# A change to a kernel

A Trainium2 kernel in Tile. Each change is traced through the code before it is run; then its result is given, and at the end why.

## The inputs

From the reference program:

~~~python
kernel_name = 'mk_decoder_preln_d1_seqx_r4_360aa9'
~~~

The reference program's inputs, by name, type and shape:

~~~text
x: float32 [8, 112, 512]
ctx_2048: float32 [8, 375, 512]
L0_attn_Wqkv_w: float32 [1536, 512]
L0_attn_Wqkv_b: float32 [1536]
L0_xattn_ln_w: float32 [512]
L0_xattn_ln_b: float32 [512]
L0_xattn_wq: float32 [2048, 512]
L0_xattn_wq_scale: float32 []
L0_xattn_q_in_scale: float32 [512]
L0_xattn_wqx: float32 [2048, 512]
L0_xattn_wqx_scale: float32 []
L0_xattn_qx_in_scale: float32 [512]
L0_xattn_wk: float32 [1024, 512]
L0_xattn_wk_scale: float32 []
L0_xattn_k_in_scale: float32 [512]
L0_xattn_wv: float32 [1024, 512]
L0_xattn_wv_scale: float32 []
L0_xattn_v_in_scale: float32 [512]
L0_xattn_w_kv_x: float32 [2048, 512]
L0_xattn_qln_w: float32 [128]
L0_xattn_qln_b: float32 [128]
L0_xattn_kln_w: float32 [128]
L0_xattn_kln_b: float32 [128]
L0_xattn_qxln_w: float32 [128]
L0_xattn_qxln_b: float32 [128]
L0_xattn_kxln_w: float32 [128]
L0_xattn_kxln_b: float32 [128]
L0_xattn_wproj: float32 [512, 4096]
L0_xattn_proj_w_scale: float32 []
L0_xattn_proj_in_scale: float32 []
L0_xattn_proj_smooth: float32 [4096]
L0_ffn_w_gate_up: float32 [4096, 512]
L0_ffn_w_proj: float32 [512, 2048]
~~~

## The kernel

This version passes the check below. Parts that the changes do not touch are left out, as marked.

~~~python
from contextlib import ExitStack
import ml_dtypes
import numpy as np
import concourse.bass as bass
import concourse.tile as tile
from concourse import mybir
from concourse._compat import with_exitstack
from concourse.masks import make_causal_mask, make_identity
F32 = mybir.dt.float32
F32R = mybir.dt.float32r
BF = mybir.dt.bfloat16
U16 = mybir.dt.uint16
AF = mybir.ActivationFunctionType
ALU = mybir.AluOpType
AX = mybir.AxisListType
P = 128
B, S, H = 8, 112, 512
HB = B // 2
SH = HB * S
KC = H // P
NT = B * S // P
SC, NJ, CJ = 375, 3, 125
LN_EPS = 1e-5
RMS_EPS = float(2.0**-23)
FF = 2048
CLIP = float(np.float32(ml_dtypes.bfloat16(1e-8)))
ISD = float(P) ** -0.5
V_QKB, V_LNW, V_LNB, V_INS, V_HLN, V_SM, V_SC = 0, 8, 12, 16, 32, 40, 72
NV = 78
# ... lines 30 to 43 left out
):
    nc = tc.nc
    const = ctx.enter_context(tc.tile_pool(name="const", bufs=1))
    xpool = ctx.enter_context(tc.tile_pool(name="x", bufs=1))
    small = ctx.enter_context(tc.tile_pool(name="small", bufs=4))
    psum = ctx.enter_context(tc.tile_pool(name="psum", bufs=4, space=bass.MemoryType.PSUM))
    dram = ctx.enter_context(tc.tile_pool(name="dram", bufs=1, space=bass.MemoryType.DRAM))
    attention = ctx.enter_context(ExitStack())
    q1 = attention.enter_context(tc.tile_pool(name="q1", bufs=1))
    w2 = attention.enter_context(tc.tile_pool(name="w2", bufs=2))
    own = attention.enter_context(ExitStack())
    q3 = own.enter_context(tc.tile_pool(name="q3", bufs=1))
    count = [0]
    def uid(s):
        count[0] += 1
        return f"{s}_{count[0]}"
    def ps():
        return psum.tile([P, 512], F32, tag="ps", name=uid("ps"))
    def pa():
        return psum.tile([P, 512], F32, tag="pa", name=uid("pa"))
    def sm(what, n, bufs=None):
        return small.tile([P, n], F32, tag=f"{what}{n}", name=uid(what), bufs=bufs)
    xs = []
    for t in range(NT):
        xs.append(xpool.tile([P, H], F32, tag=f"x{t}", name=f"x{t}"))
    def load_x(t):
        nc.sync.dma_start(out=xs[t], in_=x[t * P : (t + 1) * P, :])
    for t in range(4):
        load_x(t)
    vec = const.tile([P, NV], F32, tag="vec", name="vec")
    nc.sync.dma_start(out=vec, in_=vecs)
    ident = const.tile([P, P], F32, tag="ident", name="ident")
    make_identity(nc, ident)
    mask = const.tile([S, S], F32, tag="mask", name="mask")
    make_causal_mask(nc, mask, -10000.0)
    expo = const.tile([P, 16], F32, tag="expo", name="expo")
    nc.gpsimd.memset(expo, -0.5)
    ones1 = const.tile([P, 1], F32, tag="ones1", name="ones1")
    nc.gpsimd.memset(ones1, 1.0)
    gones = const.tile([P, P], BF, tag="gones", name="gones")
# ... lines 84 to 86 left out
    rins = const.tile([P, 16], F32, tag="rins", name="rins")
    nc.vector.reciprocal(rins, vec[:, V_INS : V_INS + 16])
    lnw = const.tile([P, 16], F32, tag="lnw", name="lnw")
    lnb = const.tile([P, 16], F32, tag="lnb", name="lnb")
# ... lines 91 to 94 left out
    rsm = const.tile([P, 32], F32, tag="rsm", name="rsm")
    nc.vector.reciprocal(rsm, vec[:, V_SM : V_SM + 32])
    nc.vector.tensor_scalar_mul(rsm[:, 0:16], rsm[:, 0:16], vec[:, V_SC + 2 : V_SC + 3])
    psc = const.tile([P, 1], F32, tag="psc", name="psc")
    nc.vector.tensor_mul(psc, vec[:, V_SC + 5 : V_SC + 6], vec[:, V_SC + 4 : V_SC + 5])
    epsc = const.tile([P, 4], F32, tag="epsc", name="epsc")
# ... lines 101 to 103 left out
    sgn = const.tile([P, 4], F32, tag="sgn", name="sgn")
    nc.vector.tensor_scalar(sgn, vec[:, V_SC : V_SC + 4], 0.0, 2.0, ALU.is_ge, ALU.mult)
    nc.vector.tensor_scalar_add(sgn, sgn, -1.0)
    hln = const.tile([P, 8], F32, tag="hln", name="hln")
# ... lines 108 to 113 left out
    def col(i):
        return vec[:, i : i + 1]
    def hcol(i):
        return hln[:, i : i + 1]
    def power(dst):
        rows, n = dst.shape
        nc.gpsimd.tensor_tensor(dst, dst, expo[:rows, :n], ALU.pow)
    def pieces(t):
        cut = S - 16 * t
        return (t, slice(16 * t, S), slice(0, cut)), (t + 1, slice(0, P - cut), slice(cut, P))
    def batch_pieces(b):
        return [(t, c, r) for t in (b - 1, b) if 0 <= t < NT for i, r, c in pieces(t) if i == b]
    def norm_stats(src, twice=False):
        st = sm("bst", 6)
        nc.vector.bn_stats(st, src)
        mv = sm("lmv", 2, 8)
        nc.vector.bn_aggr(mv, st)
        r = sm("lr", 1, 8)
        if twice:
            nc.gpsimd.tensor_scalar(r, mv[:, 1:2], 1.0 + LN_EPS, LN_EPS**2, ALU.mult, ALU.add)
        else:
            nc.gpsimd.tensor_scalar_add(r, mv[:, 1:2], LN_EPS)
        power(r)
        return mv, r
    def norm_apply(dst, src, mv, r):
        nc.vector.tensor_scalar(dst, src, mv[:, 0:1], r, ALU.subtract, ALU.mult)
    class Heads:
        def __init__(self, what, rows, n):
            self.what, self.rows, self.n, self.at = what, rows, n, 0
            self.mv = small.tile([P, n, 2], F32, tag=what + "mv", name=uid("mv"))
        def stats(self, *parts):
            for a in parts:
                st = sm("bst", 6)
                nc.vector.bn_stats(st[: self.rows], a)
                nc.vector.bn_aggr(self.mv[: self.rows, self.at, :], st[: self.rows])
                self.at += 1
        def powers(self, groups):
            rows, at = self.rows, 0
            self.r = sm(self.what + "r", self.n)
            for m, eps in groups:
                eps = eps if isinstance(eps, float) else eps[:rows]
                cut = slice(at, at + m)
                nc.gpsimd.tensor_scalar_add(self.r[:rows, cut], self.mv[:rows, cut, 1], eps)
                at += m
            power(self.r[:rows])
        def offsets(self):
            rows = self.rows
            self.nm = sm(self.what + "nm", self.n)
            nc.vector.scalar_tensor_tensor(
                self.nm[:rows], self.mv[:rows, :, 0], -1.0, self.r[:rows], ALU.mult, ALU.mult
            )
        def normalise(self, dst, src, i):
            rows = self.rows
            nc.scalar.activation(
                dst, src, AF.Identity, bias=self.nm[:rows, i : i + 1], scale=self.r[:rows, i : i + 1]
            )
    def round_a(y16, n, pool=None, bufs=2):
        pool = pool or w2
        big = pool.tile([P, n], BF, tag="f8m", name=uid("big"), bufs=bufs)
        nc.scalar.activation(big, y16, AF.Abs, scale=2.0**20)
        nc.vector.tensor_scalar(y16, y16, 448.0, -448.0, ALU.min, ALU.max)
        nc.vector.tensor_scalar(big, big, 448.0 * 2.0**20, 1.5 * 2.0**14, ALU.min, ALU.max)
        t = pool.tile([P, n], F32, tag="f8t", name=uid("f8t"), bufs=bufs)
        nc.gpsimd.tensor_tensor(t, y16, big, ALU.add)
        return t, big
    raws, split = {}, {}
    hlpool, hlkv, wpool = [], [], []
    queue = [(0, what, k) for k in range(KC) for what in (0, 1)]
    for s in range(8):
        queue += [(s, 2, k) for k in range(KC)]
        if s < 3:
            queue += [(s + 1, 1, 0), (s + 1, 1, 1), (s + 1, 0, 0), (s + 1, 0, 1)]
            queue += [(s + 1, 0, 2), (s + 1, 0, 3), (s + 1, 1, 2), (s + 1, 1, 3)]
        elif s < 7:
            queue += [(s + 1, 0, k) for k in range(KC)]
    def load_raw():
        if queue:
            s, what, k = queue.pop(0)
            w = wpool[0].tile([P, 512], F32, tag="w", name=uid("w"))
            nc.sync.dma_start(out=w, in_=wattn[s, what, :, k, :])
            raws[s, what, k] = w
    def split_chunk(s, what, k):
        w = raws.pop((s, what, k))
        pool = hlkv[0] if what == 1 else hlpool[0]
        hi = pool.tile([P, 512], F32R, tag="hl", name=uid("hi"))
        lo = pool.tile([P, 512], F32R, tag="hl", name=uid("lo"))
        if what == 2:
            nc.scalar.copy(hi, w)
            nc.gpsimd.tensor_tensor(lo, w, hi.bitcast(F32), ALU.subtract)
        else:
            if what == 0:
                cuts = [(slice(0, 512), 0 if s < 4 else 3)]
            else:
                cuts = [(slice(0, 256), 1), (slice(256, 512), 2)]
            for cut, m in cuts:
                c = col(V_INS + 4 * m + k)
                nc.scalar.activation(hi[:, cut], w[:, cut], AF.Copy, scale=c)
                nc.vector.scalar_tensor_tensor(
                    lo[:, cut], w[:, cut], c, hi[:, cut].bitcast(F32), ALU.mult, ALU.subtract
                )
        split[s, what, k] = hi, lo
        load_raw()
    HALVES = [(h % 32 + 16) % 32 for h in range(32)]
    gap = ExitStack()
    s0 = gap.enter_context(tc.tile_pool(name="s0", bufs=2))
    xq = [q3.tile([P, KC, B * S], F32R, tag=f"xq{m}", name=f"xq{m}") for m in range(3)]
    xq.append(q1.tile([P, KC, B * S], BF, tag="xq3", name="xq3"))
    normed_x, stats_x = {}, {}
    def normed_stats(t):
        stats_x[t] = norm_stats(xs[t], True)
    def normed_apply(t):
        h = s0.tile([P, H], F32, tag="h", name=uid("h"), bufs=4)
        norm_apply(h, xs[t], *stats_x.pop(t))
        normed_x[t] = h
    qtiles = [(half, k, m) for half in range(2) for k in range(KC) for m in range(4)]
    QT = (range(0, 3), range(3, NT))
    qstate = {}
    def quantise_turn(half, k):
        tp = ps()
        for i, t in enumerate(QT[half]):
            nc.tensor.transpose(
                tp[:, i * P : (i + 1) * P], normed_x[t][:, k * P : (k + 1) * P], ident
            )
        qstate["tp", half, k] = tp
    def quantise(n):
        for _ in range(n):
            t = qstate["next"] = qstate.get("next", -1) + 1
            if t < len(qtiles):
                half, k, m = qtiles[t]
                w = P * len(QT[half])
                if m == 0:
                    if ("tp", half, k) not in qstate:
                        quantise_turn(half, k)
                    qstate["ln"] = qstate.pop(("tp", half, k))[:, :w]
                elif m == 2 and k < KC - 1:
                    quantise_turn(half, k + 1)
                y = qstate["y", t] = s0.tile([P, w], BF, tag="y", name=uid("y"), bufs=3)
                at = slice(4 * m + k, 4 * m + k + 1)
                nc.scalar.activation(
                    y, qstate["ln"], AF.Identity, bias=lnb[:, at], scale=lnw[:, at]
                )
            if 0 <= t - 1 < len(qtiles):
                y = qstate.pop(("y", t - 1))
                qstate["r", t - 1] = round_a(y, y.shape[1], s0, 3)
            if 0 <= t - 3 < len(qtiles):
                half, k, m = qtiles[t - 3]
                tokens = slice(QT[half][0] * P, (QT[half][-1] + 1) * P)
                nc.vector.tensor_tensor(
                    xq[m][:, k, tokens], *qstate.pop(("r", t - 3)), ALU.subtract
                )
    with ExitStack() as st:
        a1 = st.enter_context(tc.tile_pool(name="a1", bufs=1, side="right"))
        first = ExitStack()
        a0 = first.enter_context(tc.tile_pool(name="a0", bufs=2, side="right"))
        def load_qkv(src, pool, bufs):
            ws = []
            for k in range(KC):
                w = pool.tile([P, 512], F32, tag="w", name=uid("w"), bufs=bufs)
                nc.sync.dma_start(out=w, in_=src[:, k, :])
                ws.append(w)
            return ws
        w_qk = [load_qkv(wqkv[i], a0, 8) for i in range(2)]
        tab = a1.tile([P, 4, S], F32, tag="tab", name="tab")
        nc.sync.dma_start(out=tab, in_=rope)
        for t in range(4, NT):
            load_x(t)
        w_v = load_qkv(wqkv[2], a1, 4)
        vb = a1.tile([S, H], F32, tag="vb", name="vb")
        nc.sync.dma_start(out=vb, in_=vbias.partition_broadcast(S))
        hT = a1.tile([P, KC, B * S], F32, tag="hT", name="hT")
        lns, hs = {}, {}
        def ln_apply(t):
            h = s0.tile([P, H], F32, tag="h", name=uid("h"), bufs=4)
            norm_apply(h, xs[t], *lns.pop(t))
            hs[t] = h
        def transposed(tiles):
            n, tps = len(tiles) * P, [ps() for _ in range(KC)]
            for i, t in enumerate(tiles):
                for k in range(KC):
                    nc.tensor.transpose(
                        tps[k][:, i * P : (i + 1) * P], hs[t][:, k * P : (k + 1) * P], ident
                    )
            for k in range(KC):
                nc.scalar.copy(hT[:, k, tiles[0] * P : tiles[0] * P + n], tps[k][:, :n])
        qk = {}
        def project_qk(half, oc):
            pq = pa()
            for k in range(KC):
                nc.tensor.matmul(
                    pq[:, :SH],
                    lhsT=w_qk[oc // 4][k][:, (oc % 4) * P : (oc % 4 + 1) * P],
                    rhs=hT[:, k, half * SH : (half + 1) * SH],
                    start=(k == 0),
                    stop=(k == KC - 1),
                )
            qb = a0.tile([P, HB, S], F32, tag="qb", name=uid("qb"))
            nc.scalar.activation(
                qb.rearrange("p b s -> p (b s)"), pq[:, :SH], AF.Identity, bias=col(V_QKB + oc)
            )
            sw = a0.tile([P, HB, S], F32, tag="sw", name=uid("sw"))
            nc.vector.stream_shuffle(
                sw.rearrange("p b s -> p (b s)"), qb.rearrange("p b s -> p (b s)"), HALVES
            )
            t = 2 * (oc // 4)
            c = tab[:, t : t + 1, :].to_broadcast([P, HB, S])
            s = tab[:, t + 1 : t + 2, :].to_broadcast([P, HB, S])
            d = a1.tile([P, HB, S], F32, tag=f"qk{half}_{oc}", name=f"qk{half}_{oc}")
            nc.gpsimd.tensor_tensor(qb, qb, c, ALU.mult)
            nc.vector.tensor_tensor(sw, sw, s, ALU.mult)
            nc.gpsimd.tensor_tensor(d, qb, sw, ALU.add)
            qk[half, oc] = d
        def values(b):
            pv = ps()
            for k in range(KC):
                nc.tensor.matmul(
                    pv[:S, :],
                    lhsT=hT[:, k, b * S : (b + 1) * S],
                    rhs=w_v[k],
                    start=(k == 0),
                    stop=(k == KC - 1),
                )
            v = a2.tile([S, 16, 33], F32, tag="v", name=uid("v"), bufs=3)
            nc.gpsimd.memset(v[:, :, 32:33], 1.0)
            nc.vector.tensor_tensor(
                v[:, :, 0:32],
                pv[:S, :].rearrange("p (h d) -> p h d", d=32),
                vb.rearrange("p (h d) -> p h d", d=32),
                ALU.add,
            )
            return v
        def scores(b):
            half, i = divmod(b, HB)
            banks = [pa() for _ in range(4)]
            for oc in range(4):
                for r in range(4):
                    rows = slice(32 * r, 32 * r + 32)
                    nc.tensor.matmul(
                        banks[r][:S, oc * S : (oc + 1) * S],
                        lhsT=qk[half, oc][rows, i, :],
                        rhs=qk[half, 4 + oc][rows, i, :],
                        start=True,
                        stop=True,
                    )
            return banks
        def softmaxed(banks):
            ps_ = []
            for r in range(4):
                p = a2.tile([S, 4, S], F32, tag="p", name=uid("p"), bufs=5)
                nc.vector.tensor_tensor(
                    p,
                    banks[r][:S, :SH].rearrange("p (h t) -> p h t", t=S),
                    mask.rearrange("p (o t) -> p o t", o=1).to_broadcast([S, 4, S]),
                    ALU.add,
                )
                nm = sm("amx", 4)
                nc.vector.tensor_reduce(nm[:S], p, AX.X, ALU.max, negate=True)
                nc.gpsimd.tensor_tensor(
                    p, p, nm[:S].rearrange("p (h o) -> p h o", o=1).to_broadcast([S, 4, S]), ALU.add
                )
                nc.scalar.activation(p, p, AF.Exp)
                ps_.append(p)
            return ps_
        def turned(ps_):
            pts = []
            for r in range(4):
                tp = ps()
                for oc in range(4):
                    nc.tensor.transpose(
                        tp[:S, oc * S : (oc + 1) * S], ps_[r][:, oc, :], ident[:S, :S]
                    )
                pt = a2.tile([S, 4, S], F32, tag="pt", name=uid("pt"), bufs=4)
                nc.scalar.copy(pt, tp[:S, :SH].rearrange("p (h t) -> p h t", t=S))
                pts.append(pt)
            return pts
        ots = {}
        def attended(b, v, pts):
            o = a2.tile([S, 16, 32], F32, tag="o", name=uid("o"))
            for g in range(2):
                po = ps()
                for j in range(8):
                    h = 8 * g + j
                    nc.tensor.matmul(
                        po[:S, 33 * j : 33 * j + 33],
                        lhsT=pts[h % 4][:, h // 4, :],
                        rhs=v[:, h, :],
                        start=True,
                        stop=True,
                    )
                po3 = po[:S, : 8 * 33].rearrange("p (h d) -> p h d", d=33)
                ri = sm("ari", 8)
                ri3 = ri[:S].rearrange("p (h o) -> p h o", o=1)
                nc.vector.reciprocal(ri3, po3[:, :, 32:33])
                nc.vector.tensor_tensor(
                    o[:, 8 * g : 8 * g + 8, :], po3[:, :, 0:32], ri3.to_broadcast([S, 8, 32]), ALU.mult
                )
            for t, rows, cut in batch_pieces(b):
                if t not in ots:
                    ots[t] = a2.tile([P, H], F32, tag="ot", name=uid("ot"))
                nc.sync.dma_start(out=ots[t][rows, :], in_=o[cut, :, :].rearrange("p h d -> p (h d)"))
        def added(t):
            nc.gpsimd.tensor_tensor(xs[t], xs[t], ots.pop(t), ALU.add)
        for t in range(4):
            lns[t] = norm_stats(xs[t])
        for t in range(4):
            ln_apply(t)
        transposed(range(4))
        for i, oc in enumerate((0, 4, 1, 5, 2, 6, 3, 7)):
            project_qk(0, oc)
            if i == 1:
                for t in range(4, NT):
                    lns[t] = norm_stats(xs[t])
            elif i == 2:
                for t in range(4, NT):
                    ln_apply(t)
            elif i == 3:
                transposed(range(4, NT))
        for oc in (0, 4, 1, 5, 2, 6, 3, 7):
            project_qk(1, oc)
        first.close()
        a2 = st.enter_context(tc.tile_pool(name="a2", bufs=2, side="right"))
        va, pr, pt = {}, {}, {}
        for b in range(B + 2):
            if b < B:
                va[b] = values(b)
            if b >= 2:
                attended(b - 2, va.pop(b - 2), pt.pop(b - 2))
            if b < B:
                banks = scores(b)
            if 0 <= b - 1 < B:
                pt[b - 1] = turned(pr.pop(b - 1))
            if b < B:
                pr[b] = softmaxed(banks)
            if b >= 3:
                added(b - 3)
                normed_stats(b - 3)
                if b - 3 <= 3:
                    normed_apply(b - 3)
            if b >= 6:
                quantise(4)
    hlpool.append(attention.enter_context(tc.tile_pool(name="hl", bufs=24, side="right")))
    wpool.append(attention.enter_context(tc.tile_pool(name="w", bufs=7, side="right")))
    drained = attention.enter_context(ExitStack())
    s2 = drained.enter_context(tc.tile_pool(name="s2", bufs=2, side="right"))
    hlkv.append(own.enter_context(tc.tile_pool(name="hlkv", bufs=12, side="right")))
    for _ in range(7):
        load_raw()
    for t in range(4, NT):
        normed_apply(t)
    for k in range(KC):
        split_chunk(0, 0, k)
        split_chunk(0, 1, k)
        quantise(5 if k == 3 else 4)
    quantise(2)
    gap.close()
    def both(out_, lhsT, parts, cut, first, last):
        for i, part in enumerate(parts):
            nc.tensor.matmul(
                out_, lhsT=lhsT, rhs=part[:, cut], start=first and i == 0, stop=last and i == 1
            )
    def project_q(u, lhsT):
        u.pq = pa()
        for k in range(KC):
            both(u.pq, lhsT(k), split[u.s, 0, k], slice(0, 512), k == 0, k == KC - 1)
    stats3 = {}
    def project_out(u):
        if u.b == 0:
            return
        t, po = u.b - 1, ps()
        for j in range(4):
            both(po, u.cq[:, j * P : (j + 1) * P], split[u.s, 2, j], slice(0, 512), j == 0, j == 3)
        nc.vector.scalar_tensor_tensor(xs[t], po, psc, xs[t], ALU.mult, ALU.add)
        if u.s == 7:
            stats3[t] = norm_stats(xs[t])
    qTs, kTs, ys_ = {}, {}, {}
    def turn_q(u, ln, pool):
        if u.b == NT:
            return
        tp = ps()
        for j in range(4):
            nc.tensor.transpose(tp[:, j * P : (j + 1) * P], u.q[:, j * P : (j + 1) * P], ident)
        tp3 = tp.rearrange("p (j c) -> p j c", c=P)
        for b, rows, cut in pieces(u.b):
            if (u.s, b) not in qTs:
                qTs[u.s, b] = pool.tile([P, 4, S], F32, tag="qT", name=uid("qT"), bufs=2)
            nc.scalar.activation(
                qTs[u.s, b][:, :, rows], tp3[:, :, cut], AF.Identity, bias=hcol(ln + 1), scale=hcol(ln)
            )
    def weigh(u):
        ri = sm("ri", 4)
        nc.vector.reciprocal(ri[:S], u.sums[:S])
        bc = ri[:S].rearrange("p (h o) -> p h o", o=1).to_broadcast([S, 4, u.p.shape[2]])
        nc.gpsimd.tensor_tensor(u.p, u.p, bc, ALU.mult)
    def smoothed(u, po):
        po3 = po[:, :SH].rearrange("p (h s) -> p h s", s=S)
        r = rsm[:, 4 * u.s : 4 * u.s + 4].rearrange("p (h o) -> p h o", o=1)
        for t, rows, cut in batch_pieces(u.b):
            if (u.s, t) not in ys_:
                ys_[u.s, t] = w2.tile([P, 4, P], BF, tag="f8y", name=uid("y"), bufs=3)
            nc.vector.tensor_tensor(
                ys_[u.s, t][:, :, rows], po3[:, :, cut],
                r.to_broadcast([P, 4, cut.stop - cut.start]), ALU.mult,
            )
    def rounded(u):
        if u.b == 0:
            return
        t, big = round_a(ys_.pop((u.s, u.b - 1)).rearrange("p h s -> p (h s)"), 4 * P)
        u.cq = w2.tile([P, 4 * P], F32R, tag="cq", name=uid("cq"))
        nc.gpsimd.tensor_tensor(u.cq, t, big, ALU.subtract)
    class Unit:
        def __init__(self, i, s, b):
            self.i, self.s, self.b, self.at = i, s, b, 0
    class Own(Unit):
        stages = (("normed", 1), ("turn", 1), ("score", 2), ("weigh", 2), ("turn_p", 3))
        stages += (("attend", 3), ("rounded", 4), ("out", 5))
        def project(self, g):
            tile_ = self.b < NT
            tokens = slice(self.b * P, (self.b + 1) * P)
            if tile_:
                project_q(self, lambda k: xq[0][:, k, tokens])
            advance("rounded", g)
            advance("normed", g)
            if tile_:
                heads = self.heads = Heads("own", P, 6)
                heads.stats(*[self.pq[:, j * P : (j + 1) * P] for j in range(4)])
            advance("score", g)
            advance("turn_p", g)
            advance("out", g)
            self.pkv = pa()
            for m in (0, 1) if tile_ else (1,):
                rows, n = (tokens, P) if m == 0 else (slice(self.b * S, (self.b + 1) * S), S)
                cut = slice(m * 256, (m + 1) * 256)
                for k in range(KC):
                    both(
                        self.pkv[:n, cut], xq[1 + m][:, k, rows], split[self.s, 1, k], cut,
                        k == 0, k == KC - 1,
                    )
            if tile_:
                heads.stats(*[self.pkv[:, j * P : (j + 1) * P] for j in range(2)])
                heads.powers([(4, epsc[:, 0:1]), (2, epsc[:, 1:2])])
            advance("weigh", g)
            advance("attend", g)
            advance("turn", g)
            own_background(self.s, self.b)
        def normed(self):
            self.v = s2.tile([S, 256], F32, tag="v", name=uid("v"), bufs=3)
            if self.b < NT:
                self.heads.offsets()
                self.q = s2.tile([P, 512], F32, tag="q", name=uid("q"))
                self.k = s2.tile([P, 256], F32, tag="k", name=uid("k"))
                for j in range(4):
                    cut = slice(j * P, (j + 1) * P)
                    self.heads.normalise(self.q[:, cut], self.pq[:, cut], j)
                for j in range(2):
                    cut = slice(j * P, (j + 1) * P)
                    self.heads.normalise(self.k[:, cut], self.pkv[:, cut], 4 + j)
            nc.scalar.copy(self.v, self.pkv[:S, 256:512])
        def turn(self):
            turn_q(self, 0, s2)
            if self.b == NT:
                return
            tp = ps()
            for j in range(2):
                nc.tensor.transpose(tp[:, j * P : (j + 1) * P], self.k[:, j * P : (j + 1) * P], ident)
            tp3 = tp[:, : 2 * P].rearrange("p (j c) -> p j c", c=P)
            for b, rows, cut in pieces(self.b):
                if (self.s, b) not in kTs:
                    kTs[self.s, b] = s2.tile([P, 2, S], F32, tag="kT", name=uid("kT"), bufs=2)
                nc.vector.tensor_scalar(
                    kTs[self.s, b][:, :, rows], tp3[:, :, cut], hcol(2), hcol(3), ALU.mult, ALU.add
                )
        def score(self):
            pp = ps()
            qT, kT = qTs.pop((self.s, self.b)), kTs.pop((self.s, self.b))
            for j in range(4):
                nc.tensor.matmul(
# ... lines 589 to 591 left out
            self.pp = pp
            self.nmax = sm("mx", 4)
            nc.vector.tensor_reduce(
                self.nmax[:S], pp[:S, :SH].rearrange("p (h t) -> p h t", t=S), AX.X, ALU.max, negate=True
            )
        def weigh(self):
            self.p = s2.tile([S, 4, S], F32, tag="p", name=uid("p"), bufs=1)
            self.sums = sm("sum", 4)
            for j in range(4):
                nc.scalar.activation(
                    self.p[:, j, :], self.pp[:S, j * S : (j + 1) * S], AF.Exp,
                    bias=self.nmax[:S, j : j + 1], accum_out=self.sums[:S, j : j + 1],
                )
            weigh(self)
        def turn_p(self):
            tp = ps()
            for j in range(4):
                nc.tensor.transpose(tp[:S, j * S : (j + 1) * S], self.p[:, j, :], ident[:S, :S])
            self.pT = s2.tile([S, SH], F32, tag="pT", name=uid("pT"), bufs=1)
            nc.scalar.copy(self.pT, tp[:S, :SH])
        def attend(self):
            po = ps()
            for g in range(2):
                cut = slice(g * 2 * S, (g + 1) * 2 * S)
                nc.tensor.matmul(
                    po[:, cut], lhsT=self.v[:, g * P : (g + 1) * P], rhs=self.pT[:, cut],
                    start=True, stop=True,
                )
            smoothed(self, po)
    class Context(Unit):
        stages = (("normed", 1), ("turn", 1), ("score", 1), ("weigh", 2), ("turn_p", 2))
        stages += (("attend", 2), ("rounded", 2), ("out", 3))
        def project(self, g):
            load_ct(g + 1)
            ct, tile_ = cts.pop(g), self.b < NT
            if tile_:
                xqx = xqxs.pop(g)
                project_q(self, lambda k: xqx[:, k, :])
            advance("normed", g)
            advance("weigh", g)
            if tile_:
                qn = self.qn = Heads("cq", P, 4)
                qn.stats(*[self.pq[:, j * P : (j + 1) * P] for j in range(4)])
                qn.powers([(4, epsc[:, 3:4])])
            advance("out", g)
            kn = self.kn = Heads("ckv", CJ, 6)
            self.pkvs = []
            def keys(j):
                pkv = pa()
                for k in range(KC):
                    nc.tensor.matmul(
                        pkv[:CJ, :],
                        lhsT=ct[:, k, j * CJ : (j + 1) * CJ],
                        rhs=wx[self.s, k],
                        start=(k == 0),
                        stop=(k == KC - 1),
                    )
                self.pkvs.append(pkv)
            def stats(j):
                kn.stats(*[self.pkvs[j][:CJ, i * P : (i + 1) * P] for i in range(2)])
            background("mid", g, 0)
            keys(0)
            if tile_:
                qn.offsets()
                self.q = c2.tile([P, 512], F32, tag="q", name=uid("q"))
                for j in range(4):
                    qn.normalise(self.q[:, j * P : (j + 1) * P], self.pq[:, j * P : (j + 1) * P], j)
            stats(0)
            background("out", g, 0)
            advance("turn_p", g)
            background("mid", g, 1)
            keys(1)
            context_splits(self.s, self.b)
            for turn in range(2):
                background("store", g, turn)
                background("load", g, turn)
                background("in", g, turn)
            stats(1)
            background("out", g, 1)
            advance("attend", g)
            advance("turn", g)
            advance("rounded", g)
            keys(2)
            expand_q(g + 1)
            stats(2)
            kn.powers([(6, LN_EPS)])
            advance("score", g)
        def normed(self):
            self.kn.offsets()
            self.k = c2.tile([CJ, NJ, 256], F32, tag="k", name=uid("k"), bufs=1)
            self.v = c2.tile([CJ, NJ, 256], F32, tag="v", name=uid("v"))
            for j in range(NJ):
                for i in range(2):
                    cut = slice(i * P, (i + 1) * P)
                    self.kn.normalise(self.k[:, j, cut], self.pkvs[j][:CJ, cut], 2 * j + i)
                nc.scalar.copy(self.v[:, j, :], self.pkvs[j][:CJ, 256:512])
        def turn(self):
            turn_q(self, 4, c2)
            self.kT = c2.tile([P, 2, SC], F32, tag="kT", name=uid("kT"), bufs=1)
            for g in range(2):
                tp = ps()
                for j in range(NJ):
                    nc.tensor.transpose(
                        tp[:, j * CJ : (j + 1) * CJ],
                        self.k[:, j, g * P : (g + 1) * P],
                        ident[:CJ, :CJ],
                    )
                nc.vector.tensor_scalar(
                    self.kT[:, g, :], tp[:, :SC], hcol(6), hcol(7), ALU.mult, ALU.add
                )
        def score(self):
            self.p = c2.tile([S, 4, SC], F32, tag="p", name=uid("p"), bufs=1)
            self.sums = sm("sum", 4)
            qT = qTs.pop((self.s, self.b))
            for j in range(4):
                pp = ps()
# ... lines 708 to 713 left out
                )
                nm = sm("cmx", 1)
                nc.vector.tensor_reduce(nm[:S], pp[:S, :SC], AX.X, ALU.max, negate=True)
                nc.scalar.activation(
                    self.p[:, j, :], pp[:S, :SC], AF.Exp, bias=nm[:S], accum_out=self.sums[:S, j : j + 1]
                )
        def weigh(self):
            weigh(self)
        def turn_p(self):
            self.pT = c2.tile([CJ, NJ, SH], F32, tag="pT", name=uid("pT"), bufs=1)
            for j in range(NJ):
                tp = ps()
                for h in range(4):
                    nc.tensor.transpose(
                        tp[:CJ, h * S : (h + 1) * S],
                        self.p[:, h, j * CJ : (j + 1) * CJ],
                        ident[:S, :S],
                    )
                nc.scalar.copy(self.pT[:, j, :], tp[:CJ, :SH])
# ... lines 733 to 749 left out
    live = []
    def advance(stage, g):
        for u in live:
            if u.at < len(u.stages) and u.stages[u.at][0] == stage and u.i + u.stages[u.at][1] <= g:
                getattr(u, stage)()
                u.at += 1
    def own_background(s, b):
        if b < 4:
            split_chunk(s, 2, b)
        if s < 3 and b in (4, 5):
            split_chunk(s + 1, 1, b - 4)
        if b >= 5:
            split_chunk(s + 1, 0, b - 5)
        if b == 7:
            split_chunk(s + 1, 0, 3)
            if s < 3:
                split_chunk(s + 1, 1, 2)
                split_chunk(s + 1, 1, 3)
    NU = FF // 256
    done, chunks = {}, []
    for u in range(NU):
        for name in [("gu", u)] + ([("down", u // 2)] if u % 2 else []):
            done[name] = dram.tile([P, 4, 512], BF, tag=f"{name[0]}{name[1]}", name=uid("done"))
            chunks += [(name, k) for k in range(4)]
    tpool, tern = [], {}
    def tern_load(c):
        (what, i), k = chunks[c]
        w = tpool[0].tile([P, 512], F32, tag="tr", name=uid("tr"), bufs=4)
        nc.sync.dma_start(out=w, in_=(wgu if what == "gu" else wdown)[i, :, k, :])
        tern[c] = w
    def tern_in(c):
        w = tern.pop(c)
        wh = tpool[0].tile([P, 512], BF, tag="tw", name=uid("tw"), bufs=6)
        nc.scalar.activation(wh, w, AF.Copy, scale=0.5)
        aw = tpool[0].tile([P, 512], BF, tag="ta", name=uid("ta"), bufs=4)
        nc.scalar.activation(aw, w, AF.Abs)
        tern[c] = wh, aw
    def tern_mid(c):
# ... lines 788 to 790 left out
        g = tpool[0].tile([P, 512], BF, tag="tg", name=uid("tg"), bufs=2)
        nc.vector.tensor_scalar_max(g, pg, CLIP / 2.0)
        th = tpool[0].tile([P, 512], BF, tag="th", name=uid("th"), bufs=6)
# ... lines 794 to 800 left out
    def tern_out(c):
        wh, th = tern.pop(c)
        nc.gpsimd.tensor_tensor(th, th, wh, ALU.subtract)
        nc.gpsimd.tensor_tensor(th, th, wh, ALU.add)
        tern[c] = th
    def tern_store(c):
        name, k = chunks[c]
        nc.sync.dma_start(out=done[name][:, k, :], in_=tern.pop(c))
    def context_splits(s, b):
        if b < 3:
            split_chunk(s, 2, b)
            if b == 2:
                split_chunk(s, 2, 3)
        elif b >= 4 and s < 7:
            split_chunk(s + 1, 0, b - 4)
            if b == 4:
                load_wx(s + 1)
    def background(stage, g, turn):
        run, lag = {
            "load": (tern_load, -2), "in": (tern_in, -1), "mid": (tern_mid, 0),
            "out": (tern_out, 1), "store": (tern_store, 2),
        }[stage]
        c = 2 * (g - 4 * B - 7 - lag) + turn
        if 0 <= c < len(chunks):
            run(c)
    cts, xqxs, wx = {}, {}, {}
    def load_ct(i):
        if i < len(units):
            t = c1.tile([P, KC, SC], F32, tag="ct", name=uid("ct"), bufs=2)
            nc.sync.dma_start(out=t, in_=ctxT[units[i].b])
            cts[i] = t
    def load_wx(s):
        for k in range(KC):
            w = c1.tile([P, 512], F32, tag="wx", name=uid("wx"), bufs=8)
            nc.sync.dma_start(out=w, in_=wattn[s, 1, :, k, :])
            wx[s, k] = w
    def expand_q(i):
        if i < len(units) and units[i].b < NT:
            b = units[i].b
            t = c2.tile([P, KC, P], F32R, tag="xqx", name=uid("xqx"))
            nc.scalar.copy(t, xq[3][:, :, b * P : (b + 1) * P])
            xqxs[i] = t
    for u in units:
        if u.i == 4 * B:
            own.close()
            c1 = attention.enter_context(tc.tile_pool(name="c1", bufs=1))
            c2 = attention.enter_context(tc.tile_pool(name="c2", bufs=2))
            load_wx(4)
            load_ct(u.i)
            expand_q(u.i)
        elif u.i == 4 * B + 5:
            drained.close()
            tpool.append(attention.enter_context(tc.tile_pool(name="tern", bufs=1)))
        live = [v for v in live if v.at < len(v.stages)]
        u.project(u.i)
        live.append(u)
    g = len(units)
    while live:
        for stage in ("normed", "weigh", "out", "turn_p", "attend", "turn", "rounded", "score"):
            advance(stage, g)
        for turn in range(2):
            background("store", g, turn)
        live = [v for v in live if v.at < len(v.stages)]
        g += 1
    attention.close()
    f1 = ctx.enter_context(tc.tile_pool(name="f1", bufs=1))
    f2 = ctx.enter_context(tc.tile_pool(name="f2", bufs=2))
    halves, wfs = {}, {}
    def load_half(what, i):
        t = f2.tile([P, 4, 512], BF, tag="wh", name=uid("wh"), bufs=4)
        nc.sync.dma_start(out=t, in_=done[what, i])
        halves[what, i] = t
    def expand_w(what, i):
        d = f2.tile([P, 4, 512], F32R, tag=f"wf_{what}", name=uid("wf"))
        t = halves.pop((what, i))
        if what == "gu":
            nc.scalar.activation(d, t, AF.Copy, scale=2.0)
        else:
            nc.gpsimd.tensor_scalar_mul(d, t, 2.0)
        wfs[what, i] = d
    for name in (("gu", 0), ("gu", 1), ("down", 0)):
        load_half(*name)
    expand_w("gu", 0)
    hT = [f1.tile([P, KC, B * S], F32R, tag=f"h3T{m}", name=f"h3T{m}") for m in range(2)]
    CUTS = slice(0, 4 * P), slice(4 * P, NT * P)
    for cols in CUTS:
        n, tps = cols.stop - cols.start, [ps() for _ in range(KC)]
        for i in range(n // P):
            t = cols.start // P + i
            h = f2.tile([P, H], F32, tag="h", name=uid("h"), bufs=4)
            norm_apply(h, xs[t], *stats3[t])
            for k in range(KC):
                nc.tensor.transpose(tps[k][:, i * P : (i + 1) * P], h[:, k * P : (k + 1) * P], ident)
        for k in range(KC):
            nc.scalar.copy(hT[0][:, k, cols], tps[k][:, :n])
# ... lines 896 to 900 left out
    sq = f1.tile([P, B * S], F32, tag="sq", name="sq")
    ys = [f1.tile([P, H], F32, tag=f"y{t}", name=f"y{t}") for t in range(NT)]
    hid = None
    parted, downs = [], []
    def part():
        if not parted:
            return
        d, at, cols, first = parted.pop()
        nc.scalar.copy(at[0], d)
        nc.vector.tensor_tensor(at[1], d, at[0].bitcast(F32), ALU.subtract)
        if first:
            nc.scalar.activation(sq[:, cols], d, AF.Square)
        else:
            s2_ = f2.tile([P, cols.stop - cols.start], F32, tag="s2", name=uid("s2"))
            nc.scalar.activation(s2_, d, AF.Square)
            nc.gpsimd.tensor_tensor(sq[:, cols], sq[:, cols], s2_, ALU.add)
    def down(c, hid, last):
        wd = wfs.pop(("down", c))
        if last:
# ... lines 920 to 947 left out
    for u in range(NU):
        wcur = wfs.pop(("gu", u))
        if u % 2 == 0:
            hid = [f2.tile([P, 4, B * S], F32R, tag=f"hid{m}", name=uid("hid")) for m in range(2)]
# ... lines 952 to 955 left out
        for blk in range(2):
            for cols in CUTS:
                pair, n = [], cols.stop - cols.start
                d = f2.tile([P, n], F32, tag="sg", name=uid("sg"), bufs=3)
# ... lines 960 to 987 left out
def kernel(**inputs):
# ... lines 989 to 991 left out
    def X(name):
        return a["L0_xattn_" + name]
    def columns(v):
        return v.reshape(-1, P).T
    def by_input(w):
        return w.reshape(-1, 512, KC, P).transpose(0, 3, 2, 1)
    def by_output(w):
        return w.reshape(512, -1, 4, P).transpose(1, 3, 2, 0)
    def beside(k, v):
        return np.concatenate([k.reshape(-1, 256, 512), v.reshape(-1, 256, 512)], 1).reshape(-1, 512)
# ... lines 1002 to 1024 left out
    c, s = np.tile(np.concatenate([cos, cos]), (4, 1)), np.tile(np.concatenate([-sin, sin]), (4, 1))
# ... lines 1026 to 1040 left out
    for name, v in arrays.items():
        v = np.ascontiguousarray(v)
        sent[f"in_{name}"] = v
        args.append(
            nc.dram_tensor(f"in_{name}", v.shape, mybir.dt.from_np(v.dtype), kind="ExternalInput").ap()
        )
    out = nc.dram_tensor("out_0", (B, S, H), F32, kind="ExternalOutput").ap()
    rows = out.rearrange("b s h -> (b s) h")
# ... lines 1049 to 1053 left out
~~~

## The check

Each version is built for the chip and then run in the instruction-level simulator with its race detector on. The run must end, and the outputs must be finite and agree with the reference within bounds. A version can fail by a data race, a semaphore race, a deadlock, NaN or inf, wrong values, a read of memory that it has not written, or a refusal by the build. The simulator fills memory that was never written with NaN and refuses most reads of bytes that still belong to an earlier tile. Tile gives a tile its slot at its first write; tiles of one tag take their slots in the order in which the code first writes them, while other ready work may be reordered; a deadlock over slots is found when the kernel is built.

## Change 1, to the kernel above

~~~diff
--- before.py
+++ after.py
@@ -155,13 +155,10 @@
                 cut = slice(at, at + m)
                 nc.gpsimd.tensor_scalar_add(self.r[:rows, cut], self.mv[:rows, cut, 1], eps)
                 at += m
+            self.nm = sm(self.what + "nm", self.n)
+            nc.gpsimd.tensor_scalar_mul(self.nm[:rows], self.mv[:rows, :, 0], -1.0)
             power(self.r[:rows])
-        def offsets(self):
-            rows = self.rows
-            self.nm = sm(self.what + "nm", self.n)
-            nc.vector.scalar_tensor_tensor(
-                self.nm[:rows], self.mv[:rows, :, 0], -1.0, self.r[:rows], ALU.mult, ALU.mult
-            )
+            nc.gpsimd.tensor_tensor(self.nm[:rows], self.nm[:rows], self.r[:rows], ALU.mult)
         def normalise(self, dst, src, i):
             rows = self.rows
             nc.scalar.activation(
@@ -178,7 +175,7 @@
         return t, big
     raws, split = {}, {}
     hlpool, hlkv, wpool = [], [], []
-    queue = [(0, what, k) for k in range(KC) for what in (0, 1)]
+    queue = [(0, what, k) for what in (0, 1) for k in range(KC)]
     for s in range(8):
         queue += [(s, 2, k) for k in range(KC)]
         if s < 3:
@@ -225,28 +222,31 @@
         h = s0.tile([P, H], F32, tag="h", name=uid("h"), bufs=4)
         norm_apply(h, xs[t], *stats_x.pop(t))
         normed_x[t] = h
-    qtiles = [(half, k, m) for half in range(2) for k in range(KC) for m in range(4)]
+    qgroups = [(0, k, (0, 1, 2, 3)) for k in range(KC)] + [(1, k, (0, 1, 2)) for k in range(KC)]
+    qgroups += [(1, k, (3,)) for k in range(KC)]
+    qtiles = [(i, half, k, m) for i, (half, k, ms) in enumerate(qgroups) for m in ms]
     QT = (range(0, 3), range(3, NT))
     qstate = {}
-    def quantise_turn(half, k):
+    def quantise_turn(i):
+        half, k, _ = qgroups[i]
         tp = ps()
-        for i, t in enumerate(QT[half]):
+        for i_, t in enumerate(QT[half]):
             nc.tensor.transpose(
-                tp[:, i * P : (i + 1) * P], normed_x[t][:, k * P : (k + 1) * P], ident
+                tp[:, i_ * P : (i_ + 1) * P], normed_x[t][:, k * P : (k + 1) * P], ident
             )
-        qstate["tp", half, k] = tp
+        qstate["tp", i] = tp
     def quantise(n):
         for _ in range(n):
             t = qstate["next"] = qstate.get("next", -1) + 1
             if t < len(qtiles):
-                half, k, m = qtiles[t]
+                i, half, k, m = qtiles[t]
                 w = P * len(QT[half])
-                if m == 0:
-                    if ("tp", half, k) not in qstate:
-                        quantise_turn(half, k)
-                    qstate["ln"] = qstate.pop(("tp", half, k))[:, :w]
-                elif m == 2 and k < KC - 1:
-                    quantise_turn(half, k + 1)
+                if m == qgroups[i][2][0]:
+                    if ("tp", i) not in qstate:
+                        quantise_turn(i)
+                    qstate["ln"] = qstate.pop(("tp", i))[:, :w]
+                if m == qgroups[i][2][-1] and i + 1 < len(qgroups) and qgroups[i + 1][0] == half:
+                    quantise_turn(i + 1)
                 y = qstate["y", t] = s0.tile([P, w], BF, tag="y", name=uid("y"), bufs=3)
                 at = slice(4 * m + k, 4 * m + k + 1)
                 nc.scalar.activation(
@@ -256,7 +256,7 @@
                 y = qstate.pop(("y", t - 1))
                 qstate["r", t - 1] = round_a(y, y.shape[1], s0, 3)
             if 0 <= t - 3 < len(qtiles):
-                half, k, m = qtiles[t - 3]
+                _, half, k, m = qtiles[t - 3]
                 tokens = slice(QT[half][0] * P, (QT[half][-1] + 1) * P)
                 nc.vector.tensor_tensor(
                     xq[m][:, k, tokens], *qstate.pop(("r", t - 3)), ALU.subtract
@@ -264,6 +264,8 @@
     with ExitStack() as st:
         a1 = st.enter_context(tc.tile_pool(name="a1", bufs=1, side="right"))
         first = ExitStack()
+        second = ExitStack()
+        a2 = second.enter_context(tc.tile_pool(name="a2", bufs=2))
         a0 = first.enter_context(tc.tile_pool(name="a0", bufs=2, side="right"))
         def load_qkv(src, pool, bufs):
             ws = []
@@ -317,7 +319,7 @@
             t = 2 * (oc // 4)
             c = tab[:, t : t + 1, :].to_broadcast([P, HB, S])
             s = tab[:, t + 1 : t + 2, :].to_broadcast([P, HB, S])
-            d = a1.tile([P, HB, S], F32, tag=f"qk{half}_{oc}", name=f"qk{half}_{oc}")
+            d = a1.tile([P, HB, S], F32, tag=f"qk{oc}", name=uid("qk"))
             nc.gpsimd.tensor_tensor(qb, qb, c, ALU.mult)
             nc.vector.tensor_tensor(sw, sw, s, ALU.mult)
             nc.gpsimd.tensor_tensor(d, qb, sw, ALU.add)
@@ -410,8 +412,6 @@
                 if t not in ots:
                     ots[t] = a2.tile([P, H], F32, tag="ot", name=uid("ot"))
                 nc.sync.dma_start(out=ots[t][rows, :], in_=o[cut, :, :].rearrange("p h d -> p (h d)"))
-        def added(t):
-            nc.gpsimd.tensor_tensor(xs[t], xs[t], ots.pop(t), ALU.add)
         for t in range(4):
             lns[t] = norm_stats(xs[t])
         for t in range(4):
@@ -427,44 +427,56 @@
                     ln_apply(t)
             elif i == 3:
                 transposed(range(4, NT))
-        for oc in (0, 4, 1, 5, 2, 6, 3, 7):
+        va, pr, pt = {}, {}, {}
+        def joined(t):
+            nc.gpsimd.tensor_tensor(xs[t], xs[t], ots.pop(t), ALU.add)
+            normed_stats(t)
+            normed_apply(t)
+        def batch(b, last):
+            least = last - HB
+            if b < last:
+                va[b] = values(b)
+            if b - 2 >= least:
+                attended(b - 2, va.pop(b - 2), pt.pop(b - 2))
+            if b < last:
+                banks = scores(b)
+            if least <= b - 1 < last:
+                pt[b - 1] = turned(pr.pop(b - 1))
+            if b < last:
+                pr[b] = softmaxed(banks)
+        for b in range(HB):
+            batch(b, HB)
+        for i, oc in enumerate((0, 4, 1, 5, 2, 6, 3, 7)):
             project_qk(1, oc)
+            if i < 2:
+                batch(HB + i, HB)
+                joined(i)
+            elif i == 4:
+                joined(2)
+            elif i > 4:
+                quantise(2)
         first.close()
-        a2 = st.enter_context(tc.tile_pool(name="a2", bufs=2, side="right"))
-        va, pr, pt = {}, {}, {}
-        for b in range(B + 2):
-            if b < B:
-                va[b] = values(b)
-            if b >= 2:
-                attended(b - 2, va.pop(b - 2), pt.pop(b - 2))
-            if b < B:
-                banks = scores(b)
-            if 0 <= b - 1 < B:
-                pt[b - 1] = turned(pr.pop(b - 1))
-            if b < B:
-                pr[b] = softmaxed(banks)
-            if b >= 3:
-                added(b - 3)
-                normed_stats(b - 3)
-                if b - 3 <= 3:
-                    normed_apply(b - 3)
+        for b in range(HB, B):
+            batch(b, B)
+            quantise(3 if b < 6 else 2)
             if b >= 6:
-                quantise(4)
+                joined(b - 3)
     hlpool.append(attention.enter_context(tc.tile_pool(name="hl", bufs=24, side="right")))
     wpool.append(attention.enter_context(tc.tile_pool(name="w", bufs=7, side="right")))
+    for _ in range(7):
+        load_raw()
+    for b in range(B, B + 2):
+        batch(b, B)
+        for k in range(2):
+            split_chunk(0, 0, 2 * (b - B) + k)
+        joined(b - 3)
+    second.close()
     drained = attention.enter_context(ExitStack())
     s2 = drained.enter_context(tc.tile_pool(name="s2", bufs=2, side="right"))
     hlkv.append(own.enter_context(tc.tile_pool(name="hlkv", bufs=12, side="right")))
-    for _ in range(7):
-        load_raw()
-    for t in range(4, NT):
-        normed_apply(t)
     for k in range(KC):
-        split_chunk(0, 0, k)
         split_chunk(0, 1, k)
-        quantise(5 if k == 3 else 4)
-    quantise(2)
-    gap.close()
+        quantise(1)
     def both(out_, lhsT, parts, cut, first, last):
         for i, part in enumerate(parts):
             nc.tensor.matmul(
@@ -557,7 +569,6 @@
         def normed(self):
             self.v = s2.tile([S, 256], F32, tag="v", name=uid("v"), bufs=3)
             if self.b < NT:
-                self.heads.offsets()
                 self.q = s2.tile([P, 512], F32, tag="q", name=uid("q"))
                 self.k = s2.tile([P, 256], F32, tag="k", name=uid("k"))
                 for j in range(4):
@@ -652,7 +663,6 @@
             background("mid", g, 0)
             keys(0)
             if tile_:
-                qn.offsets()
                 self.q = c2.tile([P, 512], F32, tag="q", name=uid("q"))
                 for j in range(4):
                     qn.normalise(self.q[:, j * P : (j + 1) * P], self.pq[:, j * P : (j + 1) * P], j)
@@ -677,7 +687,6 @@
             kn.powers([(6, LN_EPS)])
             advance("score", g)
         def normed(self):
-            self.kn.offsets()
             self.k = c2.tile([CJ, NJ, 256], F32, tag="k", name=uid("k"), bufs=1)
             self.v = c2.tile([CJ, NJ, 256], F32, tag="v", name=uid("v"))
             for j in range(NJ):
@@ -851,9 +860,12 @@
         elif u.i == 4 * B + 5:
             drained.close()
             tpool.append(attention.enter_context(tc.tile_pool(name="tern", bufs=1)))
+        elif u.i == B:
+            gap.close()
         live = [v for v in live if v.at < len(v.stages)]
         u.project(u.i)
         live.append(u)
+        quantise((4, 4, 3, 2, 2, 2, 2)[u.i] if u.i < 7 else 0)
     g = len(units)
     while live:
         for stage in ("normed", "weigh", "out", "turn_p", "attend", "turn", "rounded", "score"):
~~~

### Trace

1. Hunks in diff order.
 - `powers` now makes `self.nm` on gpsimd, and `offsets` and its three calls go. Touches tags `ownnm6`, `cqnm4`, `ckvnm6` in `small`.
 - The first eight entries of `queue` are reordered (tag `w`).
 - `qtiles` is regrouped through `qgroups`. `quantise_turn(i)` is keyed by group and issued at the last m of the group before (tag `ps`, 4 banks).
 - `a2` moves to the left side, in `second`, opened before `a0`.
 - `qk{half}_{oc}` becomes `qk{oc}`, one slot for two halves.
 - `added` becomes `joined`. Batches 0-3 run before `project_qk(1, oc)`, 4-7 after it, and drain steps 8-9 run after `hl` and `w` open.
 - `gap.close()` moves to `u.i == B`, and `quantise` is also called after each `project`.

2. `nm`: `tensor_scalar_mul(self.nm[:rows], self.mv[:rows, :, 0], -1.0)` reads every column of `mv`. Is each column filled when `powers` runs? Own fills 4+2 of 6 first, `qn` 4 of 4, and `kn` three times 2 of 6. `power` has written `r` before `nm*r`. All operands are SBUF, so the Trainium skill's rule that GpSimd cannot touch PSUM is met. The value remains -mean*r. `nm` now lives as long as `r`, which already has four buffers.

3. `queue`: the seven `load_raw()` calls bring (0,0,0..3) and (0,1,0..2). `split_chunk(0,0,0)` ends by loading (0,1,3). Later `raws.pop` calls find their keys: what 0 for k 0-3 in the drain loop, then what 1. `hlkv[0]` is first needed at `split_chunk(0, 1, k)`, after its append. `hlpool` and `wpool` are appended before the drain.

4. Pool stacking. Left: q1, w2, q3, s0, a2; right: a1, a0. `first.close()` drops a0, the `with` exit drops a1, then hl, w open on the right. `second.close()` drops a2 from above s0, `gap.close()` drops s0 before `own.close()` at 32 drops q3. Last-in first-out holds on both sides.

5. Space. a1: tab 1792 + w 8192 + vb 2048 + hT 14336 + qk 8*1792 = 40704. a0: 16384 + 7168 = 23552. a2: v 6336, p 8960, pt 7168, o 4096, ot 4096 = 30656. Together 94912. Drain: hl 49152 + w 14336 + a2 30656 = 94144. The old version already held hl, w, s2 (18176) and hlkv (24576) = 106240 above the same base including s0, so neither new sum is the peak.

6. Shared `qk{oc}`: does the half-1 write wait on a reader later in code? `scores(0..3)` all stand in `for b in range(HB): batch(b, HB)`, before `project_qk(1, 0)`. The steps `batch(4, 4)` and `batch(5, 4)` have `b < last` false, so read no qk. Readers precede the reuse.

7. Batch bookkeeping. First run, least 0: b=2 attended(0), b=3 attended(1), b=4 attended(2) and turned(3), b=5 attended(3). Second run, least 4: b=6 attended(4), b=7 attended(5), b=8 attended(6) and turned(7), b=9 attended(7). Every `va`, `pr`, `pt` key is popped once. Steps 8 and 9 use no tile of a1, so a1 and its `hT`, `w_v` may be closed.

8. `joined(t)` needs attended(t) and attended(t+1). joined(0) after attended(2), joined(1) after 3, joined(2) later; joined(3) after 4, (4) after 5, (5) after 6, (6) after 7. The residual never takes a half-filled `ot`. All LN reads of `xs` were issued by i=3 of the first projection loop.

9. Tag `ot`, two slots. attended(2) in `batch(4, 4)` writes ot1's second piece, then first-writes ot2 while ot0 is still unread; `joined(0)` stands after it in code. Formerly `added(0)` came at b=3. Is that a cycle? ot2's DMA waits for ot0's release, which needs the gpsimd add `xs[0], xs[0], ots.pop(0)`. That add needs ot0's two DMAs (attended 0 and 1) and xs[0], nothing from ot2. It allocates no tile, so tag order does not tie it behind ot2, and it is ready work that may be placed first. ot3 against joined(1) has the same shape: ot1 is complete from attended(2), whose ot1 DMA precedes ot2's. For ot4, ot5, ot6 the freeing joined(2), (3), (4) already precede. No cycle, though this is the tightest place.

10. Other a2 tags: v3 takes v0's slot after attended(0) at b=2; `pt` of b-1 follows attended(b-2); `p` of b follows turned(b-1) except for one spare. At the run boundary all earlier readers have been issued.

11. `quantise` count: 16+12+4 = 32 tiles. Steps: i=5,6,7 give 6 (t 0-5); b=4 t 6-8; b=5 t 9-11; b=6 t 12,13; b=7 t 14,15; k loop t 16-19. Turns for half 0 come at t=0, 3, 7, 11, all after joined(2). At t=15 the next group's half is 1, so no early turn. At t=16 `quantise_turn(4)` reads `normed_x[3..6]`, complete after joined(6).

12. Tag `h`, 4 slots: n0-n3 follow the freed LN tiles; n4 at joined(4) needs n0 released, whose last turn was at t=11. n5 and n6 use n1 and n2, likewise done.

13. Are `xq` writes ahead of their reads? Tile t's subtract happens at step t+3. Unit 0 needs half 0 (t 0-15), finished at index 18, before index 19 ends the k loop. Unit 2's value rows end at 335, below 384. Unit 3's rows 336-447 and its token tile 3 need half 1, m 0-2: t 16-27, finished at index 30. Steps before `project(3)`: 20+4+4+3 = 31, last index 30. Exactly met. m=3 ends at index 34, after unit 4, while `xq[3]` is read from unit 32. The 39 steps exceed the 35 needed and all guards bound t. s0 closes at unit 8, after the last call at unit 6.

14. `ps` pressure: the turn at the last m precedes the last read of `ln`, so two banks are held briefly and one between calls. Own holds `pp` from score to weigh; two banks remain for the single-tile users. `transposed`, which takes four at once, precedes any quantise. The `y` readers depend on no later `ps` tile.

15. Weighing. Partly unseen lines (Context.attend, units, score) carry no visible call to the removed methods; units are taken as s-major, consistent with `u.i == 4 * B`. No fault is found. The riskiest new access is ot2's first write ahead of joined(0), closed by the add's dependence on ot0 and xs[0] alone. Next is xq at unit 3, closed by the 31 steps. The forecast is a pass.

Verdict before the run: it passes the check (chance of passing: 80 in 100).

### Result

The version passed the check. It also gave the right result on a Trainium2 chip.

## Why change 1 passed

A near version deadlocked:

~~~text
DeadlockException: Deadlock detected!
Tile pt_178_768 (needed by I-769, InstTensorCopy from kernel.py::386) is waiting for a slot of tag 'pt' of pool 'a2' (bufs=4); all of that tag's slots are held by pt_158_703, pt_160_710, pt_162_717, pt_164_724.
Tile ps_194_815 (needed by I-816, InstMatmult from kernel.py::396) is waiting for a slot of tag 'ps' of pool 'psum' (bufs=4); all of that tag's slots are held by ps_177_763, ps_179_770, ps_181_777, ps_183_784.
If the tiles on a line above must be live at the same time, raise bufs= for their tag or give some of them another tag.
  line 1062, in kernel: with tile.TileContext(nc) as tc:
~~~

From that version to this one:

~~~diff
--- before.py
+++ after.py
@@ -167,7 +167,8 @@
     def round_a(y16, n, pool=None, bufs=2):
         pool = pool or w2
+        big = pool.tile([P, n], BF, tag="f8m", name=uid("big"), bufs=bufs)
+        nc.scalar.activation(big, y16, AF.Abs, scale=2.0**20)
         nc.vector.tensor_scalar(y16, y16, 448.0, -448.0, ALU.min, ALU.max)
-        big = pool.tile([P, n], BF, tag="f8m", name=uid("big"), bufs=bufs)
-        nc.vector.tensor_scalar(big, y16, 2.0**20, 1.5 * 2.0**14, ALU.mult, ALU.abs_max)
+        nc.vector.tensor_scalar(big, big, 448.0 * 2.0**20, 1.5 * 2.0**14, ALU.min, ALU.max)
         t = pool.tile([P, n], F32, tag="f8t", name=uid("f8t"), bufs=bufs)
         nc.gpsimd.tensor_tensor(t, y16, big, ALU.add)
@@ -433,5 +434,5 @@
             normed_apply(t)
         def batch(b, last):
-            least = b // HB * HB if b < B else HB
+            least = last - HB
             if b < last:
                 va[b] = values(b)
@@ -448,12 +449,10 @@
         for i, oc in enumerate((0, 4, 1, 5, 2, 6, 3, 7)):
             project_qk(1, oc)
-            if i == 0:
-                pt[HB - 1] = turned(pr.pop(HB - 1))
-                joined(0)
-            elif i in (1, 2):
-                attended(i + 1, va.pop(i + 1), pt.pop(i + 1))
-            elif i in (3, 4):
-                joined(i - 2)
-            else:
+            if i < 2:
+                batch(HB + i, HB)
+                joined(i)
+            elif i == 4:
+                joined(2)
+            elif i > 4:
                 quantise(2)
         first.close()
~~~

The tightest place is the seam between the two halves of the batches. Tag `pt` has `bufs=4`, and one call of `turned` fills all four, so the tiles of batch 3 need `attended(2)` to release those of batch 2.

In this version `batch(HB + i, HB)` at `i` = 0 runs `attended(b - 2, va.pop(b - 2), pt.pop(b - 2))` before `pt[b - 1] = turned(pr.pop(b - 1))`. `least = last - HB` gives 0 there, so neither call is skipped. The earlier formula gives 4 for b = 4 and would skip both.

The near version ran `pt[HB - 1] = turned(pr.pop(HB - 1))` at `i == 0` and `attended(i + 1, ...)` only at `i` 1 and 2. The message fits. `pt_178_768` is the tile of batch 3's first copy, blocked by four `pt` tiles that are batch 2's by the `uid` count: 165 to 172 go to `softmaxed` for batch 3 and 173 to 176 to `project_qk(1, 0)`. The four transpose tiles of batch 3, `ps_177_763` to `ps_183_784`, then fill tag `ps`, waiting for their copies. `ps_194_815`, by the same count the first `po` of `attended(2)`, finds no bank, so the `pt` slots are never released.

The slot rule comes from the message and the stated first-write order. Nothing of the near version reached a chip; this version passed there as well as in the simulator.

The trace in hindsight. Step 10 decided the seam with "`pt` of b-1 follows attended(b-2)", and step 7 gave the order at b = 4. Neither traced the coupling to `ps`: one `turned` can hold all four `ps` banks while its copies wait for `pt`, and step 14 did not count that. Steps 9 and 15 gave the risk to `ot` instead; the pass settles that it makes no deadlock.

Recounted and right: 94912 and 94144 bytes against 106240, 32 quantise tiles, 31 steps before `project(3)`, 39 in all. Step 15 rested on left-out lines for the removed `offsets` calls and the order of `units`; the pass bears it out.

To carry over. When a software pipeline is split or its drain is moved, check at the seam whether the consumer which frees a fully used tag stands in code before the producer that refills it; if it does not, check that the consumer needs nothing that waits behind that producer, and whether that producer's waiting PSUM tiles can take every slot the consumer needs.
